# Edge-MLP hidden layer of the in-order convolution run as two 64-row matmuls into two PSUM banks, with the scalar, weight and ramp buffers rearranged to suit

A Trainium2 kernel in raw Bass, reviewed for correctness before it was run.

## The reference

~~~python
import numpy as np
import jax
import jax.numpy as jnp
def _softmax(x, axis=-1):
    return jax.nn.softmax(x, axis=axis)
def _gelu(x):
    return jax.nn.gelu(x, approximate=True)
def _silu(x):
    return jax.nn.silu(x)
def _sigmoid(x):
    return jax.nn.sigmoid(x)
def _layernorm(x, axis=-1, eps=1e-05):
    m = jnp.mean(x, axis=axis, keepdims=True)
    v = jnp.var(x, axis=axis, keepdims=True)
    return (x - m) / jnp.sqrt(v + eps)
def _scatter_add(tgt, idx, src, axis=0):
    return tgt.at[idx].add(src)
def _segment_sum(src, seg, n):
    return jax.ops.segment_sum(src, seg, n)
kernel_name = 'mk_gnn_resnorm_d2_gnn_r8_756aa2'
def setup_inputs(seed: int=0):
    np.random.seed(seed)
    _w = jnp.asarray
    def _rec_inputs():
        import jax
        import jax.numpy as jnp
        _gk = jax.random.key(seed)
        x = -0.0001126 + 1 * jax.random.normal(jax.random.fold_in(_gk, 1), (12500, 256), jnp.float32)
        _s = jax.random.randint(jax.random.fold_in(_gk, 2), (100000,), 0, 12500, jnp.int32)
        _d = jax.random.randint(jax.random.fold_in(_gk, 3), (100000,), 0, 12500, jnp.int32)
        _loop = jnp.arange(12500, dtype=jnp.int32)
        src = jnp.concatenate([_s, _d, _loop])
        dst = jnp.concatenate([_d, _s, _loop])
        _o = jnp.argsort(dst, stable=True)
        src = src[_o]
        dst = dst[_o]
        edge_attr_4 = 0.00117183 + 1.0004 * jax.random.normal(jax.random.fold_in(_gk, 12), (212500, 4), jnp.float32)
        edge_attr_8 = -0.000615933 + 0.999959 * jax.random.normal(jax.random.fold_in(_gk, 13), (212500, 8), jnp.float32)
        node_vec1 = jax.random.uniform(jax.random.fold_in(_gk, 15), (12500, 1), jnp.float32, 0.0, 1)
        return (x, src, dst, edge_attr_4, edge_attr_8, node_vec1)
    x, src, dst, edge_attr_4, edge_attr_8, node_vec1 = _rec_inputs()
    def _L0_gnn_setup():
        import jax, jax.numpy as jnp
        import numpy as np
        import math
        N = 3750
        E = 75000
        MUL = 64
        NES = 8
        FCN = 64
        NUM_NEIGHBORS = 20.0
        SILU_NORM = 1.679
        INV_SQRT3 = 1.0 / math.sqrt(3.0)
        def _split(x):
            return (x[:, :MUL], x[:, MUL:].reshape(-1, MUL, 3))
        key = jax.random.key(seed)
        ks = jax.random.split(key, 16)
        inp = {'node_input': jax.random.normal(ks[0], (N, 4 * MUL), jnp.float32), 'node_attr': jnp.ones((N, 1), jnp.float32), 'edge_src': jax.random.randint(ks[1], (E,), 0, N), 'edge_dst': jax.random.randint(ks[2], (E,), 0, N), 'edge_attr': jax.random.normal(ks[3], (E, 4), jnp.float32), 'edge_scalars': jax.random.normal(ks[4], (E, NES), jnp.float32), 'sc_w0': jax.random.normal(ks[5], (MUL, MUL), jnp.float32), 'sc_w1': jax.random.normal(ks[6], (MUL, MUL), jnp.float32), 'lin1_w0': jax.random.normal(ks[7], (MUL, MUL), jnp.float32), 'lin1_w1': jax.random.normal(ks[8], (MUL, MUL), jnp.float32), 'fc_w1': jax.random.normal(ks[9], (NES, FCN), jnp.float32), 'fc_w2': jax.random.normal(ks[10], (FCN, 4 * MUL), jnp.float32), 'lin2_w00': jax.random.normal(ks[11], (MUL, MUL), jnp.float32), 'lin2_w01': jax.random.normal(ks[12], (MUL, MUL), jnp.float32), 'lin2_w10': jax.random.normal(ks[13], (MUL, MUL), jnp.float32), 'lin2_w11': jax.random.normal(ks[14], (MUL, MUL), jnp.float32)}
        return inp
    _L0_gnn_all = _L0_gnn_setup()
    _L0_gnn_in = {k: v for k, v in _L0_gnn_all.items() if k in ('sc_w0', 'sc_w1', 'lin1_w0', 'lin1_w1', 'fc_w1', 'fc_w2', 'lin2_w00', 'lin2_w01', 'lin2_w10', 'lin2_w11')}
    del _L0_gnn_all
    def _L1_gnn_setup():
        import jax, jax.numpy as jnp
        import numpy as np
        N_NODES = 6250
        N_EDGES = 100000
        IN_CH = 256
        HEADS = 8
        HEAD_DIM = 32
        NEG_SLOPE = 0.2
        LN_EPS = 1e-05
        SOFTMAX_EPS = 1e-16
        key = jax.random.key(seed)
        k1, k2, k3, k4 = jax.random.split(key, 4)
        x = jax.random.normal(k1, (N_NODES, IN_CH), dtype=jnp.float32)
        edge_index = jax.random.randint(k2, (2, N_EDGES), 0, N_NODES, dtype=jnp.int64)
        lin_w = jax.random.normal(k3, (IN_CH, HEADS * HEAD_DIM), dtype=jnp.float32) * (1.0 / np.sqrt(IN_CH))
        att = jax.random.normal(k4, (HEADS, 2 * HEAD_DIM), dtype=jnp.float32) * 0.1
        ln_w = jnp.ones((HEADS * HEAD_DIM,), dtype=jnp.float32)
        ln_b = jnp.zeros((HEADS * HEAD_DIM,), dtype=jnp.float32)
        return {'x': x, 'edge_index': edge_index, 'lin_w': lin_w, 'att': att, 'ln_w': ln_w, 'ln_b': ln_b}
    _L1_gnn_all = _L1_gnn_setup()
    _L1_gnn_in = {k: v for k, v in _L1_gnn_all.items() if k in ('lin_w', 'att', 'ln_w', 'ln_b')}
    del _L1_gnn_all
    return {'x': x, 'src': src, 'dst': dst, 'edge_attr_4': edge_attr_4, 'edge_attr_8': edge_attr_8, 'node_vec1': node_vec1, 'L0_gnn_sc_w0': _L0_gnn_in['sc_w0'], 'L0_gnn_sc_w1': _L0_gnn_in['sc_w1'], 'L0_gnn_lin1_w0': _L0_gnn_in['lin1_w0'], 'L0_gnn_lin1_w1': _L0_gnn_in['lin1_w1'], 'L0_gnn_fc_w1': _L0_gnn_in['fc_w1'], 'L0_gnn_fc_w2': _L0_gnn_in['fc_w2'], 'L0_gnn_lin2_w00': _L0_gnn_in['lin2_w00'], 'L0_gnn_lin2_w01': _L0_gnn_in['lin2_w01'], 'L0_gnn_lin2_w10': _L0_gnn_in['lin2_w10'], 'L0_gnn_lin2_w11': _L0_gnn_in['lin2_w11'], 'L1_gnn_lin_w': _L1_gnn_in['lin_w'], 'L1_gnn_att': _L1_gnn_in['att'], 'L1_gnn_ln_w': _L1_gnn_in['ln_w'], 'L1_gnn_ln_b': _L1_gnn_in['ln_b']}
def reference(x, src, dst, edge_attr_4, edge_attr_8, node_vec1, L0_gnn_sc_w0, L0_gnn_sc_w1, L0_gnn_lin1_w0, L0_gnn_lin1_w1, L0_gnn_fc_w1, L0_gnn_fc_w2, L0_gnn_lin2_w00, L0_gnn_lin2_w01, L0_gnn_lin2_w10, L0_gnn_lin2_w11, L1_gnn_lin_w, L1_gnn_att, L1_gnn_ln_w, L1_gnn_ln_b):
    import jax
    import jax.numpy as jnp
    def _L0_gnn_ref(node_input, node_attr, edge_src, edge_dst, edge_attr, edge_scalars, sc_w0, sc_w1, lin1_w0, lin1_w1, fc_w1, fc_w2, lin2_w00, lin2_w01, lin2_w10, lin2_w11):
        import jax, jax.numpy as jnp
        import numpy as np
        import math
        N = 3750
        E = 75000
        MUL = 64
        NES = 8
        FCN = 64
        NUM_NEIGHBORS = 20.0
        SILU_NORM = 1.679
        INV_SQRT3 = 1.0 / math.sqrt(3.0)
        def _split(x):
            return (x[:, :MUL], x[:, MUL:].reshape(-1, MUL, 3))
        n = node_input.shape[0]
        inv_mul = 1.0 / math.sqrt(MUL)
        x0, x1 = _split(node_input)
        a = node_attr
        s0 = x0 @ sc_w0 * a * inv_mul
        s1 = jnp.einsum('nuc,uv->nvc', x1, sc_w1) * a[:, :, None] * inv_mul
        y0 = x0 @ lin1_w0 * a * inv_mul
        y1 = jnp.einsum('nuc,uv->nvc', x1, lin1_w1) * a[:, :, None] * inv_mul
        h = jax.nn.silu(edge_scalars @ fc_w1 * (1.0 / math.sqrt(NES))) * SILU_NORM
        w = h @ fc_w2 * (1.0 / math.sqrt(FCN))
        w_a, w_b, w_c, w_d = (w[:, :MUL], w[:, MUL:2 * MUL], w[:, 2 * MUL:3 * MUL], w[:, 3 * MUL:])
        xg0 = y0[edge_src]
        xg1 = y1[edge_src]
        ea0 = edge_attr[:, :1]
        ea1 = edge_attr[:, 1:4]
        mid0 = w_a * xg0 * ea0
        mid1 = w_b * jnp.einsum('euc,ec->eu', xg1, ea1) * INV_SQRT3
        mid2 = (w_c * xg0)[:, :, None] * ea1[:, None, :]
        mid3 = (w_d * ea0)[:, :, None] * xg1
        mids = jnp.concatenate([mid0, mid1, mid2.reshape(-1, 3 * MUL), mid3.reshape(-1, 3 * MUL)], axis=1)
        agg = jax.ops.segment_sum(mids, edge_dst, num_segments=n)
        agg = agg * (1.0 / math.sqrt(NUM_NEIGHBORS))
        z0a = agg[:, :MUL]
        z0b = agg[:, MUL:2 * MUL]
        z1a = agg[:, 2 * MUL:5 * MUL].reshape(n, MUL, 3)
        z1b = agg[:, 5 * MUL:].reshape(n, MUL, 3)
        inv2 = 1.0 / math.sqrt(2 * MUL)
        o0 = (z0a @ lin2_w00 + z0b @ lin2_w01) * a * inv2
        o1 = (jnp.einsum('nuc,uv->nvc', z1a, lin2_w10) + jnp.einsum('nuc,uv->nvc', z1b, lin2_w11)) * a[:, :, None] * inv2
        c_s = math.sin(math.pi / 8.0)
        c_x = math.cos(math.pi / 8.0)
        out0 = c_s * s0 + c_x * o0
        out1 = c_s * s1 + c_x * o1
        return jnp.concatenate([out0, out1.reshape(n, 3 * MUL)], axis=1)
    def _L1_gnn_ref(x, edge_index, lin_w, att, ln_w, ln_b):
        import jax, jax.numpy as jnp
        import numpy as np
        N_NODES = 6250
        N_EDGES = 100000
        IN_CH = 256
        HEADS = 8
        HEAD_DIM = 32
        NEG_SLOPE = 0.2
        LN_EPS = 1e-05
        SOFTMAX_EPS = 1e-16
        N = x.shape[0]
        src, dst = (edge_index[0], edge_index[1])
        xp = (x @ lin_w).reshape(N, HEADS, HEAD_DIM)
        att_i, att_j = (att[:, :HEAD_DIM], att[:, HEAD_DIM:])
        a_i = jnp.einsum('nhc,hc->nh', xp, att_i)
        a_j = jnp.einsum('nhc,hc->nh', xp, att_j)
        alpha = a_i[dst] + a_j[src]
        alpha = jnp.where(alpha >= 0, alpha, NEG_SLOPE * alpha)
        amax = jax.ops.segment_max(alpha, dst, num_segments=N)
        amax = jnp.where(jnp.isfinite(amax), amax, 0.0)
        ex = jnp.exp(alpha - amax[dst])
        denom = jax.ops.segment_sum(ex, dst, num_segments=N)
        alpha = ex / (denom[dst] + SOFTMAX_EPS)
        msg = xp[src] * alpha[:, :, None]
        out = jax.ops.segment_sum(msg, dst, num_segments=N)
        out = out.reshape(N, HEADS * HEAD_DIM)
        mu = out.mean(axis=-1, keepdims=True)
        var = ((out - mu) ** 2).mean(axis=-1, keepdims=True)
        out = (out - mu) * jax.lax.rsqrt(var + LN_EPS) * ln_w + ln_b
        out = jax.nn.elu(out)
        return out + x
    edge_index = jnp.stack([src, dst])
    x = _layernorm(x + _L0_gnn_ref(x, node_vec1, src, dst, edge_attr_4, edge_attr_8, L0_gnn_sc_w0, L0_gnn_sc_w1, L0_gnn_lin1_w0, L0_gnn_lin1_w1, L0_gnn_fc_w1, L0_gnn_fc_w2, L0_gnn_lin2_w00, L0_gnn_lin2_w01, L0_gnn_lin2_w10, L0_gnn_lin2_w11), axis=-1)
    x = _layernorm(x + _L1_gnn_ref(x, edge_index, L1_gnn_lin_w, L1_gnn_att, L1_gnn_ln_w, L1_gnn_ln_b), axis=-1)
    return x
_drawn_inputs = setup_inputs
def setup_inputs(seed=0):
    import zlib
    import numpy as np
    out = dict(_drawn_inputs(seed))
    spreads = {'L1_gnn_ln_w': (1.0, 0.2), 'L1_gnn_ln_b': (0.0, 0.1)}
    factors = {}
    for name, (base, spread) in spreads.items():
        noise = np.random.default_rng([zlib.crc32(name.encode()), seed]).standard_normal(out[name].shape)
        drawn = base * np.exp(spread * noise) if base else spread * noise
        out[name] = jnp.asarray(drawn.astype(out[name].dtype))
    for name, factor in factors.items():
        out[name] = (out[name] * factor).astype(out[name].dtype)
    return out
~~~

## The kernel before

This version passed the check below.

Parts that the change does not touch are left out, as marked.

~~~python
import math
from contextlib import ExitStack
import concourse.bass as bass
from concourse import mybir
from concourse.alu_op_type import AluOpType as ALU
F32 = mybir.dt.float32
I32 = mybir.dt.int32
ACT = mybir.ActivationFunctionType
AX = mybir.AxisListType.X
P = 128
NODES = 12500
EDGES = 212500
FEAT = 256
MUL = 64
SCALARS = 8
HEADS = 8
HEAD_DIM = FEAT // HEADS
BATCH = 7
BATCHES = 2 * math.ceil(NODES / P / BATCH / 2)
NODE_TILES = BATCHES * BATCH
NODES_PAD = NODE_TILES * P
TILES = 14
HALF = TILES // 2
GROUP = TILES * P
GROUPS = 2 * math.ceil(EDGES / GROUP / 2)
EDGES_PAD = GROUPS * GROUP
PER_ROW = EDGES_PAD // P
WINDOW = 128
TABLE = NODES_PAD + WINDOW
ROUNDS = math.ceil(NODES_PAD / WINDOW)
ROUND_BLOCK = 14
BANKS = 4
AHEAD = 3
TURN = 4
SUB_TURN = 3
RUN = 3
SUB = RUN * P
ROWS = 32
GROUP_SUBS = 4
SUB_TILES = GROUP_SUBS * RUN
SUB_GROUPS = math.ceil(EDGES / (GROUP_SUBS * SUB))
SUBS = SUB_GROUPS * GROUP_SUBS
FULL_SUBS = math.ceil(EDGES / SUB)
TURN_SUBS = SUB_TURN * GROUP_SUBS
SUB_TURNS = math.ceil(SUB_GROUPS / SUB_TURN)
NODE_PAIR = 2 * P
NODE_PAIRS = NODES_PAD // NODE_PAIR
LOOP_PAIRS = SUB_TURNS - 2
TAIL_PAIRS = NODE_PAIRS - LOOP_PAIRS
SUM_WIDE = 10 * MUL
SUB_META = 6 * GROUP_SUBS * RUN
ATT_GROUPS = math.ceil(EDGES / GROUP)
HIDDEN_AT, COPY_AT, ADD_AT = 7, 1, 4
NEG = -1e30
SILU_NORM = 1.679
LN_EPS = 1e-5
SOFTMAX_EPS = 1e-16
NEG_SLOPE = 0.2
C_S = math.sin(math.pi / 8.0)
C_X = math.cos(math.pi / 8.0)
CONV_SCALE = C_X / math.sqrt(20.0) / math.sqrt(2 * MUL)
SELF_SCALE = C_S / math.sqrt(MUL)
# ... lines 63 to 82 left out
class Phase:
# ... lines 84 to 92 left out
    def sb(self, name, shape, dt=F32):
        return self.stack.enter_context(self.nc.sbuf_tensor(f"{self.name}_{name}", shape, dt))
    def ps(self, name, shape, dt=F32):
        return self.stack.enter_context(self.nc.psum_tensor(f"{self.name}_{name}", shape, dt))
    def sem(self, name):
        owner = self if self.kept is None else self.kept
        s = owner.stack.enter_context(self.nc.semaphore(f"{self.name}_{name}"))
# ... lines 100 to 115 left out
def project_sources(nc, io, c, y, att):
    DEEP = 4
    with Phase(nc, "lin1") as ph:
# ... lines 119 to 129 left out
        NODE_WEIGHTS = 14 + 2 * HEADS
# ... lines 131 to 141 left out
        with nc.Block(no_gpsimd_drain=True) as block:
# ... lines 143 to 262 left out
            def _(pe):
# ... lines 264 to 276 left out
                for s in range(BATCHES):
                    pe.wait_ge(x_in[s % DEEP], 16 * (s // DEEP + 1))
                    for k in range(BATCH):
                        if s > 0:
                            pe.wait_ge(scaled, BATCH * (s - 1) + k + 1)
                        for h in range(2):
                            mm = nc.tensor.matmul(acc[k][:, h * P:(h + 1) * P], xt[:, s % DEEP, h, k], w[:, h, :],
                                                  start=True, stop=True, skip_group_check=True)
                        mm.then_inc(product, 1)
                    if s == 1:
                        spread_starts()
                    if s == BATCHES - 2:
                        pe.wait_ge(node_w_in, 16 * NODE_WEIGHTS)
                        pe.wait_ge(starts_done, 2)
                        for r in range(2):
                            for h in range(2):
                                mm = nc.tensor.matmul(psum_place[:, 2 * HEADS * r:2 * HEADS * (r + 1)],
                                                      w_proj_t[:, h, r * P:(r + 1) * P], w_att[:, h], start=(h == 0),
                                                      stop=(h == 1), skip_group_check=True)
                        mm.then_inc(att_w_done, 1)
            @block.scalar
            def _(act):
                act.wait_ge(factored, 1)
                for s in range(BATCHES):
                    if s >= DEEP:
                        act.wait_ge(y_out[s % DEEP], 16 * (s // DEEP))
                    for k in range(BATCH):
                        act.wait_ge(product, BATCH * s + k + 1)
                        nc.scalar.activation(yb[:, s % DEEP, k], acc[k][:, 0:FEAT], ACT.Copy,
                                             scale=c["factor8"][:, BATCH * s + k:BATCH * s + k + 1]).then_inc(scaled, 1)
                act.wait_ge(att_w_done, 1)
                nc.scalar.activation(c["w_proj"][:, :, FEAT:],
# ... lines 309 to 311 left out
def clear_tables(nc, tables):
    with Phase(nc, "clear") as ph:
        zeros = ph.sb("zeros", [P, 4096])
        zeroed, cleared = ph.sem("zeroed"), ph.sem("cleared")
        with nc.Block() as block:
# ... lines 317 to 320 left out
            def _(pool):
                pool.wait_ge(zeroed, 1)
                n = 0
                for table in tables:
                    rows = table.rearrange("(p r) f -> p (r f)", p=P)
                    width = rows.shape[1]
                    for at in range(0, width, 4096):
                        size = min(4096, width - at)
                        pool.dma_start(rows[:, at:at + size], zeros[:, 0:size]).then_inc(cleared, 16)
                        n += 1
                pool.wait_ge(cleared, 16 * n)
# ... lines 332 to 369 left out
def convolve_edges(nc, io, c, y, sums):
    with Phase(nc, "conv") as ph:
# ... lines 372 to 389 left out
        with nc.Block() as block:
            @block.vector
            def _(dve):
                nc.vector.memset(fc1[:], 0.0).then_inc(zeroed, 1)
                nc.vector.memset(fc2[:], 0.0).then_inc(zeroed, 1)
                nc.vector.memset(es[:], 0.0).then_inc(zeroed, 1)
                dve.wait_ge(weights_in, 16 * 4)
                nc.vector.tensor_scalar(fc2[:], fc2[:], SILU_NORM / math.sqrt(MUL), None,
                                        ALU.mult).then_inc(scaled, 1)
# ... lines 399 to 402 left out
            def _(sp):
                sp.wait_ge(zeroed, 3)
                for h in range(2):
                    sp.dma_start(fc1[h * SCALARS:(h + 1) * SCALARS, h * MUL:(h + 1) * MUL], io["fc_w1"])\
                        .then_inc(weights_in, 16)
                    sp.dma_start(fc2[h * MUL:(h + 1) * MUL, h], io["fc_w2"]).then_inc(weights_in, 16)
                sp.wait_ge(weights_in, 16 * 4)
        with Phase(nc, "conv_r") as rs:
            place = place_windows(nc, c, rs, psum_a[0])
# ... lines 412 to 418 left out
            def one_round():
                place()
                with nc.Block() as block:
                    @block.sync
                    def _(sp):
                        def pair(i, first, last):
                            for b in range(2):
                                g = 2 * i + b
                                if not first:
                                    wait_alone(sp, h_done, g - 1)
                                    wait_alone(sp, ad_done, TILES * (g - 1))
                                    wait_alone(sp, mids_done, TILES * (g - 1))
                                sp.dma_start(ids[:, b], io["ids"][bass.ds(g, 1)].rearrange("o p k -> (o p) k"))\
                                    .then_inc(meta_in[b], 16)
                                sp.dma_start(ea[:, b], io["edge_attr"][bass.ds(g, 1)]
                                             .rearrange("o p k -> (o p) k")).then_inc(meta_in[b], 16)
                                sp.dma_start(es[0:2 * SCALARS, b],
                                             io["edge_scalars_t"][:, bass.ds(g * HALF * P, HALF * P)])\
                                    .then_inc(meta_in[b], 16)
                        in_pairs(sp, GROUPS, pair)
                    @block.gpsimd
                    def _(pool):
# ... lines 441 to 447 left out
                        def pair(i, first, last):
                            for b in range(2):
                                g = 2 * i + b
                                wait_alone(pool, meta_in[b], 48 * (i + 1))
                                for k in range(TILES):
                                    if not first:
# ... lines 454 to 469 left out
                    def _(pe):
                        def hidden(g, b, i, first):
                            pe.wait_ge(meta_in[b], 48 * (i + 1))
                            if not first:
                                pe.wait_ge(silu_done, g)
                            half = HALF * P // 2
                            for q in range(2):
                                mm = nc.tensor.matmul(psum_h[q][:, 0:half], fc1[:],
                                                      es[:, b, q * half:(q + 1) * half], start=True, stop=True)
                            mm.then_inc(h_done, 1)
                        def weigh(g, b, k, t, first):
                            pe.wait_ge(silu_done, g + 1)
                            if not first:
                                pe.wait_ge(mids_done, t - BANKS + 1)
                            nc.tensor.matmul(psum_w[(TILES * b + k) % BANKS][:, 0:4].rearrange("p q f -> p (q f)"),
                                             ht[:, b, k % HALF], fc2[:, k // HALF], start=True, stop=True,
                                             skip_group_check=True).then_inc(w_done, 1)
                        def pair(i, first, last):
                            if first:
# ... lines 489 to 514 left out
                    def _(act):
                        def silu(g, b, first):
                            act.wait_ge(h_done, g + 1)
                            if not first:
                                act.wait_ge(w_done, TILES * (g - 1))
# ... lines 520 to 530 left out
                        def pair(i, first, last):
                            if first:
                                silu(0, 0, True)
                            for b in range(2):
                                g = 2 * i + b
                                for k in range(TILES):
# ... lines 537 to 542 left out
                                    nc.scalar.activation(mids[:, s, 0:4], raw[:, s, 0:4], ACT.Copy,
                                                         scale=ea[:, b, 4 * k:4 * k + 1]).then_inc(ad_done, 1)
                            if last:
                                copy_out(GROUPS - 1, 1, False)
                        in_pairs(act, GROUPS, pair, 2)
                    @block.vector
                    def _(dve):
                        def select(g, b, i, half, first):
                            if half == 0:
                                dve.wait_ge(meta_in[b], 48 * (i + 1))
                                nc.vector.tensor_scalar(rel[:], ids[:, b, TILES:2 * TILES],
                                                        c["start_b"][:, bass.ds(g, 1)], None,
# ... lines 555 to 560 left out
                            nc.vector.tensor_tensor(
                                sel[:, b, part], rel[:, part].unsqueeze(2).to_broadcast(shape),
                                c["ramp"][:].unsqueeze(1).to_broadcast(shape), ALU.is_equal).then_inc(sel_done, 1)
                        def dot_products(g, b, i, half):
                            n = 2 * g + half
# ... lines 566 to 615 left out
                rs.clear()
            rounds(nc, c, one_round)
def in_subs(eng, body, peeled=3):
    in_turns(eng, SUB_GROUPS, SUB_TURN, body, peeled)
def convolve_in_order(nc, io, c, y, sums, x1, xpa, att, kept):
    PAIRS = SUB_TILES // 2
    HALF_PAIRS = PAIRS // 2
    DEPTH = SUB_TILES
    LEAD = 10
    with Phase(nc, "sub", kept) as ph:
        fc1 = ph.sb("fc1", [P, P])
        fc2 = ph.sb("fc2", [P, 4 * MUL])
        es = ph.sb("es", [P, SUB_TURN, PAIRS * P])
        meta = ph.sb("meta", [P, SUB_TURN, SUB_META], I32)
        ids = meta[:, :, 0:2 * SUB_TILES].rearrange("p b (d k) -> p b d k", d=2)
        ea = meta[:, :, 2 * SUB_TILES:].bitcast(F32).rearrange("p b (k f) -> p b k f", f=4)
        ht = ph.sb("ht", [P, SUB_TURN, PAIRS, P])
        xg = ph.sb("xg", [P, SUB_TURN, SUB_TILES, FEAT])
        rel = ph.sb("rel", [P, SUB_TURN, SUB_TILES])
        sel = ph.sb("sel", [P, SUB_TURN, SUB_TILES, 4, ROWS])
        mids = ph.sb("mids", [P, DEPTH, 8, MUL])
        agg_s = ph.sb("agg_s", [P, SUB_TURN, GROUP_SUBS, 4 * MUL])
        start_b = c["sub_start_b"]
        zeros = ph.sb("zeros", [P, SUM_WIDE])
        node_rows = ph.sb("node_rows", [P, TAIL_PAIRS, 2, 5, P])
# ... lines 641 to 645 left out
        node_x = ph.sb("node_x", [P, TAIL_PAIRS, 2, FEAT])
        fold_rows = ph.sb("fold_rows", [P, 2, 2 * P])
        rows_t = ph.sb("rows_t", [P, 2, 4, P])
        pre = ph.sb("pre", [P, 2, FEAT])
        stats = ph.sb("stats", [P, 2, 6])
        mean_var = ph.sb("mean_var", [P, 2, 2])
        std = ph.sb("std", [P, 2])
        rstd = ph.sb("rstd", [P, 2])
        out = ph.sb("out", [P, 2, 2, FEAT])
        out_t = ph.sb("out_t", [P, 2, 2, P])
        proj = ph.sb("proj", [P, 2, 2, FEAT + HEADS])
        proj_a = ph.sb("proj_a", [P, 2, 2, 2 * HEADS])
        psum_h = ph.ps("h", [P, 512])
        psum_w = ph.ps("w", [P, 4, 512])
        psum_a = [ph.ps(f"a{b}", [P, 512]) for b in range(2)]
        psum_own = ph.ps("dve", [P, 512])
        ramp = psum_own[:, 0:ROWS]
        zeroed, weights_in, scaled = ph.sem("zeroed"), ph.sem("weights_in"), ph.sem("scaled")
        set_up = ph.sem("set_up")
        cleared_es = ph.sem("cleared_es")
        meta_in = [ph.sem(f"meta_in{b}") for b in range(SUB_TURN)]
        rows_in = [[ph.sem(f"rows_in{b}_{u}") for u in range(PAIRS)] for b in range(SUB_TURN)]
        h_done, silu_done, w_done = ph.sem("h_done"), ph.sem("silu_done"), ph.sem("w_done")
        rel_done, sel_done, mids_done = ph.sem("rel_done"), ph.sem("sel_done"), ph.sem("mids_done")
        agg_done, evens_summed = ph.sem("agg_done"), ph.sem("evens_summed")
        copied = ph.sem("agg_copied")
        stored = [ph.sem(f"stored{n}") for n in range(2)]
        sums_in = [ph.sem(f"sums_in{n}") for n in range(TAIL_PAIRS)]
        x_in = [ph.sem(f"x_in{n}") for n in range(TAIL_PAIRS)]
        x1_out = [ph.sem(f"x1_out{n}") for n in range(2)]
        proj_out = [ph.sem(f"proj_out{n}") for n in range(2)]
# ... lines 677 to 683 left out
        LAST_SUBS = FULL_SUBS - GROUP_SUBS * (SUB_GROUPS - 1)
        LAST_TILES = LAST_SUBS * RUN
# ... lines 686 to 701 left out
        with nc.Block(no_gpsimd_drain=True) as block:
            @block.sync
            def _(sp):
                def load(g, b, i):
                    if has(i, b, -SUB_TURN):
                        for u in range(PAIRS):
                            wait_alone(sp, rows_in[b][u], 32 * i)
                        wait_alone(sp, sel_done, g - SUB_TURN + 1)
                        wait_alone(sp, h_done, 2 * (g - SUB_TURN + 1))
                    sp.dma_start(meta[:, b], io["sub_meta"][bass.ds(g, 1)].rearrange("o p k -> (o p) k"))\
                        .then_inc(meta_in[b], 16)
                    if is_pair(i, 0):
                        sp.wait_ge(cleared_es, b + 1)
                    sp.dma_start(es[0:2 * SCALARS, b], io["sub_scalars_t"][:, bass.ds(g * PAIRS * P, PAIRS * P)])\
                        .then_inc(meta_in[b], 16)
                starts = [sp.alloc_register(f"sub_start{n}") for n in range(TURN_SUBS)]
                def load_starts(i):
                    sp.load(starts, c["sub_first"][0:1, bass.ds(TURN_SUBS * i, TURN_SUBS)])
                def store(g, b, n):
                    table, landed = sums[n % 2], stored[n % 2]
                    wait_alone(sp, copied, GROUP_SUBS * g + n + 1)
                    wait_alone(sp, landed, stored_of(GROUP_SUBS // 2 * g + n // 2))
                    at = sp.snap(starts[GROUP_SUBS * b + n], min_val=0, max_val=NODES)
                    rows = table[bass.ds(at, ROWS), :]
                    sp.dma_start(rows[:, 0:8 * MUL].rearrange("r (m f) -> m r f", m=4),
                                 agg_s[:, b, n, 0:2 * MUL]).then_inc(landed, 16)
                    sp.dma_start(rows[:, 8 * MUL:], agg_s[0:ROWS, b, n, 2 * MUL:]).then_inc(landed, 16)
                    sp.dma_start(table[bass.ds(at + ROWS, ROWS), :], zeros[0:ROWS]).then_inc(landed, 16)
                def load_x(n, buf, past):
                    if past is not None:
# ... lines 732 to 749 left out
                    sp.dma_start(pair_rows(xpa, n), proj[:, buf].rearrange("p j f -> p (j f)"))\
                        .then_inc(proj_out[buf], 16)
                    sp.dma_start(pair_rows(att, n), proj_a[:, buf].rearrange("p j f -> p (j f)"))\
                        .then_inc(proj_out[buf], 16)
                def weights():
                    for h in range(2):
                        part = slice(h * MUL, (h + 1) * MUL)
                        for to, of, n in ((0, 0, 1), (1, 2, 2), (3, 1, 1)):
                            sp.dma_start(fc2[part, MUL * to:MUL * (to + n)], io["fc_w2"][:, MUL * of:MUL * (of + n)])\
                                .then_inc(weights_in, 16)
                    sp.wait_ge(zeroed, 4)
                    for h in range(2):
                        sp.dma_start(fc1[h * SCALARS:(h + 1) * SCALARS, h * MUL:(h + 1) * MUL], io["fc_w1"])\
                            .then_inc(weights_in, 16)
                    for d in range(2):
                        for at in (0, NODES_PAD - P):
                            sp.dma_start(sums[d][at:at + P, :], zeros[:]).then_inc(stored[d], 16)
                def turn(i):
                    for b in range(SUB_TURN):
                        g = SUB_TURN * i + b
                        for n in range(GROUP_SUBS):
                            if has(i, b, -SUB_TURN):
                                store(g - SUB_TURN, b, n)
                            if n == 0 and has(i, b, 0):
                                load(g, b, i)
                            if n == 0 and b == 0 and is_pair(i, 0):
# ... lines 776 to 797 left out
                        for n in range(2):
                            times = max(t for _, _, _, buf, t in tail if buf == n)
                            sp.wait_ge(x1_out[n], 16 * times)
                            sp.wait_ge(proj_out[n], 32 * times)
                in_subs(sp, turn)
            @block.gpsimd
            def _(pool):
                def turn(i):
                    for b in range(SUB_TURN):
                        g = SUB_TURN * i + b
                        if not has(i, b, 0):
                            break
                        wait_alone(pool, meta_in[b], 32 * (i + 1))
                        for k in range(tiles_of(g)):
                            if k % 2 == 0 and (has(i, b, -1) or k >= LEAD):
                                wait_alone(pool, agg_done, SUB_TILES * g + k - LEAD + 2)
                            nc.gpsimd.indirect_dma_start(xg[:, b, k], None, y,
                                                         bass.IndirectOffsetOnAxis(ids[:, b, 0, k:k + 1], 0))\
                                .then_inc(rows_in[b][k // 2], 16)
                in_subs(pool, turn)
                for b in range(SUB_TURN):
                    for u in range(PAIRS):
                        groups = SUB_GROUPS if 2 * u < LAST_TILES else SUB_GROUPS - 1
                        pool.wait_ge(rows_in[b][u], 32 * len(range(b, groups, SUB_TURN)))
            @block.tensor
            def _(pe):
                def hidden(g, b, i, q, first):
                    if q == 0:
                        pe.wait_ge(meta_in[b], 32 * (i + 1))
                    if not (first and q == 0):
                        pe.wait_ge(silu_done, 2 * g + q)
                    part = slice(q * HALF_PAIRS * P, (q + 1) * HALF_PAIRS * P)
                    nc.tensor.matmul(psum_h[:, 0:HALF_PAIRS * P], fc1[:], es[:, b, part], start=True,
                                     stop=True).then_inc(h_done, 1)
                def weigh(g, b, u, early):
                    n = PAIRS * g + u
                    if u % HALF_PAIRS == 0:
                        pe.wait_ge(silu_done, 2 * g + 1 + u // HALF_PAIRS)
                    if not early:
                        pe.wait_ge(mids_done, 2 * n - 2)
                    for h in range(2):
                        part = slice(h * MUL, (h + 1) * MUL)
                        mm = nc.tensor.matmul(psum_w[:, 2 * (u % 2) + h, 0:4 * MUL], ht[part, b, u], fc2[part],
                                              start=True, stop=True, skip_group_check=True)
                    mm.then_inc(w_done, 1)
                def add_up(g, b, i, k):
                    s, j = k // RUN, k % RUN
# ... lines 845 to 858 left out
                    if k % 2 == 1:
                        mm.then_inc(agg_done, 2)
                    elif j == RUN - 1:
                        mm.then_inc(evens_summed, 1)
                def turn_sums(n, j, buf, bank):
                    pe.wait_ge(folded, 2 * n + j + 1)
                    for q, of in enumerate((node_rows[:, buf, j, 0], fold_rows[:, j, 0:P], fold_rows[:, j, P:],
                                            node_rows[:, buf, j, 4])):
                        mm = nc.tensor.transpose(bank[:, q * P:(q + 1) * P], of, c["ident"][:])
                    mm.then_inc(turned, 1)
                def add_self(n, buf, times, bank):
                    pe.wait_ge(turned_copied, 2 * n + 2)
                    pe.wait_ge(x_in[buf], 32 * times)
                    for j in range(2):
# ... lines 873 to 876 left out
                        for h in range(2):
                            mm = nc.tensor.matmul(z[:, h * P:(h + 1) * P], node_xt[:, buf, h, j], c["w_self"][:, h],
                                                  start=False, stop=True, skip_group_check=True)
                    mm.then_inc(z_done, 1)
                def turn_normed(n, buf, bank):
                    pe.wait_ge(out_done, n + 1)
                    for j in range(2):
                        for h in range(2):
                            mm = nc.tensor.transpose(bank[:, (2 * j + h) * P:(2 * j + h + 1) * P],
                                                     out[:, buf, j, h * P:(h + 1) * P], c["ident"][:])
                    mm.then_inc(t_done, 1)
                def project(n, j, bank):
                    pe.wait_ge(t_copied, n + 1)
                    for h in range(2):
                        mm = nc.tensor.matmul(bank[:, 0:FEAT + 2 * HEADS], out_t[:, j, h], c["w_proj"][:, h],
                                              start=(h == 0), stop=(h == 1), skip_group_check=True)
                    mm.then_inc(p_done, 1)
                def bank_of_hidden(i, b, u, g):
                    if normed_pair(i) and b == 0:
# ... lines 896 to 914 left out
                        pe.wait_ge(silu_done, 2 * g + 4)
                        add_self(i - 1, 0, i, psum_h)
                def free_hidden(i, b):
                    if b == 0 and normed_pair(i):
                        pe.wait_ge(pre_done, i - 1)
                    if b == 1 and normed_pair(i):
                        pe.wait_ge(p_copied, 2 * i - 2)
                    if b == 2 and sums_pair(i):
                        pe.wait_ge(turned_copied, 2 * i)
                def turn(i):
                    if type(i) is int and i == 0:
                        pe.wait_ge(zeroed, 4)
                        pe.wait_ge(weights_in, 16 * 8)
                        hidden(0, 0, 0, 0, True)
                        hidden(0, 0, 0, 1, True)
                        pe.wait_ge(scaled, 2)
                        weigh(0, 0, 0, True)
                        weigh(0, 0, 1, True)
                    for b in range(SUB_TURN):
                        g = SUB_TURN * i + b
                        if not has(i, b, 0):
                            break
                        more = has(i, b, 1)
                        after, after_i = (b + 1) % SUB_TURN, i + (b + 1) // SUB_TURN
                        for u in range(PAIRS):
# ... lines 940 to 970 left out
                            project(n, j, (psum_a[1], psum_h)[j])
                    if e + 1 < TAIL_PAIRS:
                        n, buf, _, _, _ = tail[e + 1]
                        for j in range(2):
                            pe.wait_ge(turned_copied, 2 * n + j - 1)
                            turn_sums(n, j, buf, psum_w[:, j])
            @block.scalar
            def _(act):
                def silu(g, b, q, early):
                    act.wait_ge(h_done, 2 * g + q + 1)
                    if q == 0 and not early:
                        act.wait_ge(w_done, PAIRS * (g - SUB_TURN + 1))
                    nc.scalar.activation(ht[:, b, q * HALF_PAIRS:(q + 1) * HALF_PAIRS].rearrange("f u p -> f (u p)"),
                                         psum_h[:, 0:HALF_PAIRS * P], ACT.Silu, scale=1.0 / math.sqrt(SCALARS))\
                        .then_inc(silu_done, 1)
                def copy_out(g, b, i, s):
                    if s % 2 == 0:
                        act.wait_ge(evens_summed, GROUP_SUBS // 2 * g + s // 2 + 1)
                    else:
                        act.wait_ge(agg_done, SUB_TILES * g + RUN * (s + 1))
                    if s < 2 and has(i, b, -SUB_TURN):
                        act.wait_ge(stored[s], stored_of(GROUP_SUBS // 2 * (g - SUB_TURN + 1)))
                    nc.scalar.activation(agg_s[:, b, s], psum_a[s % 2][:, 0:4 * MUL], ACT.Copy).then_inc(copied, 1)
                def take_sums(n, j, bank, first):
                    act.wait_ge(turned, 2 * n + j + 1)
                    if not first:
# ... lines 997 to 1057 left out
                        root(tail[e][0])
                    if e + 1 < TAIL_PAIRS:
                        for j in range(2):
                            take_sums(tail[e + 1][0], j, psum_w[:, j], False)
            @block.vector
            def _(dve):
                for b in range(SUB_TURN):
                    nc.vector.memset(es[:, b], 0.0).then_inc(cleared_es, 1)
                nc.vector.memset(fc1[:], 0.0).then_inc(zeroed, 1)
                nc.vector.memset(zeros[:], 0.0).then_inc(zeroed, 1)
                for b in range(2):
                    nc.vector.memset(psum_a[b][:], 0.0).then_inc(zeroed, 1)
                nc.vector.tensor_copy(ramp, c["ramp"][:, 0:ROWS]).then_inc(set_up, 1)
                dve.wait_ge(weights_in, 16 * 8)
                nc.vector.tensor_scalar(fc2[:], fc2[:], SILU_NORM / math.sqrt(MUL), None,
                                        ALU.mult).then_inc(scaled, 1)
                dve.wait_ge(scaled, 1)
                nc.vector.tensor_scalar(fc2[:, 3 * MUL:], fc2[:, 3 * MUL:], 1.0 / math.sqrt(3.0), None,
                                        ALU.mult).then_inc(scaled, 1)
                dve.wait_ge(set_up, 1)
                def place(g, b, i):
                    dve.wait_ge(meta_in[b], 32 * (i + 1))
                    shape = [P, GROUP_SUBS, RUN]
                    nc.vector.tensor_tensor(
                        rel[:, b].rearrange("p (s j) -> p s j", j=RUN), ids[:, b, 1].rearrange("p (s j) -> p s j", j=RUN),
                        start_b[:, bass.ds(GROUP_SUBS * g, GROUP_SUBS)].unsqueeze(2).to_broadcast(shape),
                        ALU.subtract).then_inc(rel_done, 1)
                def select(g, b, k):
                    if k == 0:
                        dve.wait_ge(rel_done, g + 1)
                    shape = [P, 4, ROWS]
                    a = nc.vector.scalar_tensor_tensor(
                        out=sel[:, b, k], in0=ramp.unsqueeze(1).to_broadcast(shape), scalar=rel[:, b, k:k + 1],
                        in1=ea[:, b, k].unsqueeze(2).to_broadcast(shape), op0=ALU.is_equal,
# ... lines 1092 to 1202 left out
def end_convolution(nc, io, c, sums, x1, xpa, att, chunks, kept=None):
    loads = 3
    OUT_AT = 5
    TURN = OUT_AT + 1
    TURNED = 4
    PAIR = 2 * BATCH
    with Phase(nc, f"mid{chunks}", kept) as ph:
# ... lines 1210 to 1248 left out
        if chunks == 4:
            with nc.Block() as block:
                @block.sync
                def _(sp):
# ... lines 1253 to 1266 left out
                    with nc.allow_non_contiguous_dma(reason="columns of the attention's block matrix, once"):
                        for h in range(HEADS):
                            at = h * HEAD_DIM % P
                            part = w_att[at:at + HEAD_DIM, h * HEAD_DIM // P, :]
                            sp.dma_start(part[:, h:h + 1], io["att_t"][HEAD_DIM:2 * HEAD_DIM, h:h + 1]).then_inc(w_in, 16)
                            sp.dma_start(part[:, HEADS + h:HEADS + h + 1], io["att_t"][0:HEAD_DIM, h:h + 1])\
                                .then_inc(w_in, 16)
# ... lines 1274 to 1301 left out
        with nc.Block(no_gpsimd_drain=chunks == 5) as block:
# ... lines 1303 to 1336 left out
            def _(pe):
                def pair(i, first, last):
                    def step(t, n, exists):
                        if exists(0):
# ... lines 1341 to 1349 left out
                            for q in range(TURNED):
                                mm = nc.tensor.transpose(psum_s[n % 2][:, q], parts[q], c["ident"][:])
                            mm.then_inc(s_turned, 1)
                        if exists(1):
                            b, j = place_of(n - 1)
# ... lines 1355 to 1371 left out
                            for h in range(2):
                                mm = nc.tensor.matmul(z[:, h * P:(h + 1) * P], xt[:, b, h, j], w_self[:, h],
                                                      start=False, stop=True, skip_group_check=True)
                            mm.then_inc(z_done, 1)
                        if exists(TURN):
                            b, j = place_of(n - TURN)
# ... lines 1378 to 1381 left out
                            for h in range(2):
                                mm = nc.tensor.transpose(psum_t[r][:, h * P:(h + 1) * P],
                                                         out[:, b, j, h * P:(h + 1) * P], c["ident"][:])
                            mm.then_inc(t_done, 1)
                        if exists(TURN + 1):
                            r = (n - TURN - 1) % 2
# ... lines 1388 to 1390 left out
                            for h in range(2):
                                mm = nc.tensor.matmul(psum_p[r][:, 0:FEAT + 2 * HEADS], out_t[:, r, h], w_proj[:, h],
                                                      start=(h == 0), stop=(h == 1))
                            mm.then_inc(p_done, 1)
                    steps(i, first, last, step)
                in_pairs(pe, BATCHES, pair, 2)
# ... lines 1397 to 1616 left out
def attend_edges(nc, io, c, xpa, att, scores, sums):
    with Phase(nc, "att") as ph:
# ... lines 1619 to 1640 left out
        def one_round():
            place()
            with nc.Block() as block:
                @block.sync
                def _(sp):
                    def pair(i, first, last):
                        for b in range(2):
# ... lines 1648 to 1651 left out
                            sp.dma_start(ids[:, b], io["ids"][bass.ds(g, 1)].rearrange("o p k -> (o p) k"))\
                                .then_inc(meta_in[b], 16)
                            sp.dma_start(sc[:, b], scores[bass.ds(g * GROUP, GROUP), :]
                                         .rearrange("(p k) (m h) -> p k m h", p=P, m=2)).then_inc(meta_in[b], 16)
                            at = sp.value_load(c["start_i"][0:1, bass.ds(g, 1)], min_val=0, max_val=NODES_PAD)
                            sp.dma_start(ai[:, b], att[bass.ds(at, WINDOW), HEADS:2 * HEADS]).then_inc(meta_in[b], 16)
                    in_pairs(sp, GROUPS, pair)
                @block.gpsimd
                def _(pool):
# ... lines 1661 to 1667 left out
                    def pair(i, first, last):
                        for b in range(2):
                            g = 2 * i + b
                            wait_alone(pool, meta_in[b], 48 * (i + 1))
                            for k in range(TILES):
                                if not first:
# ... lines 1674 to 1809 left out
def attend_in_order(nc, io, c, xpa, att, x1, out_dram, kept):
    LINE = TILES + 2
    WIDE = FEAT + HEADS
    QUARTS = math.ceil(TILES / 4)
    PARTS = ((0, 4), (4, 8), (8, 11), (11, 14))
# ... lines 1815 to 2539 left out
def gnn(nc, io, out):
    def scratch(name, shape):
        return nc.dram_tensor(name, shape, F32, kind="Internal").ap()
# ... lines 2543 to 2550 left out
    with ExitStack() as ctx:
        def keep(name, shape, dt=F32):
            return ctx.enter_context(nc.sbuf_tensor(name, shape, dt))
# ... lines 2554 to 2643 left out
def kernel(**inputs):
# ... lines 2645 to 2648 left out
    io = {name[3:-5]: nc.dram_tensor(name, v.shape, mybir.dt.from_np(v.dtype), kind="ExternalInput").ap()
          for name, v in arrays.items()}
    out = nc.dram_tensor("out_0_dram", (TABLE, FEAT), F32, kind="ExternalOutput").ap()
# ... lines 2652 to 2655 left out
~~~

## The change

The hidden layer contracts only 16 live rows, so the author splits each 384-column product into two 192-column products on the lower and upper 64 rows of the PE array, each writing its own PSUM bank, so that the two can overlap. The edge scalars and `fc1` are laid out at partitions 0 and 64 accordingly, which also halves the `es` buffer. The second bank comes from dropping the PSUM copy of the ramp, and the selection code now reads the ramp constant from SBUF. Semaphore targets rise to match the extra DMAs.

~~~diff
--- before.py
+++ after.py
@@ -624,9 +624,10 @@
     LEAD = 10
     with Phase(nc, "sub", kept) as ph:
         fc1 = ph.sb("fc1", [P, P])
         fc2 = ph.sb("fc2", [P, 4 * MUL])
-        es = ph.sb("es", [P, SUB_TURN, PAIRS * P])
+        QUARTER = PAIRS * P // 4
+        es = ph.sb("es", [P, SUB_TURN, 2, QUARTER])
         meta = ph.sb("meta", [P, SUB_TURN, SUB_META], I32)
         ids = meta[:, :, 0:2 * SUB_TILES].rearrange("p b (d k) -> p b d k", d=2)
         ea = meta[:, :, 2 * SUB_TILES:].bitcast(F32).rearrange("p b (k f) -> p b k f", f=4)
         ht = ph.sb("ht", [P, SUB_TURN, PAIRS, P])
@@ -654,15 +655,14 @@
         out = ph.sb("out", [P, 2, 2, FEAT])
         out_t = ph.sb("out_t", [P, 2, 2, P])
         proj = ph.sb("proj", [P, 2, 2, FEAT + HEADS])
         proj_a = ph.sb("proj_a", [P, 2, 2, 2 * HEADS])
-        psum_h = ph.ps("h", [P, 512])
+        psum_h2 = ph.ps("h", [P, 2, 512])
+        psum_h = psum_h2[:, 0]
         psum_w = ph.ps("w", [P, 4, 512])
         psum_a = [ph.ps(f"a{b}", [P, 512]) for b in range(2)]
-        psum_own = ph.ps("dve", [P, 512])
-        ramp = psum_own[:, 0:ROWS]
+        ramp = c["ramp"][:, 0:ROWS]
         zeroed, weights_in, scaled = ph.sem("zeroed"), ph.sem("weights_in"), ph.sem("scaled")
-        set_up = ph.sem("set_up")
         cleared_es = ph.sem("cleared_es")
         meta_in = [ph.sem(f"meta_in{b}") for b in range(SUB_TURN)]
         rows_in = [[ph.sem(f"rows_in{b}_{u}") for u in range(PAIRS)] for b in range(SUB_TURN)]
         h_done, silu_done, w_done = ph.sem("h_done"), ph.sem("silu_done"), ph.sem("w_done")
@@ -711,10 +711,12 @@
                     sp.dma_start(meta[:, b], io["sub_meta"][bass.ds(g, 1)].rearrange("o p k -> (o p) k"))\
                         .then_inc(meta_in[b], 16)
                     if is_pair(i, 0):
                         sp.wait_ge(cleared_es, b + 1)
-                    sp.dma_start(es[0:2 * SCALARS, b], io["sub_scalars_t"][:, bass.ds(g * PAIRS * P, PAIRS * P)])\
-                        .then_inc(meta_in[b], 16)
+                    scalars = io["sub_scalars_t"][:, bass.ds(g * PAIRS * P, PAIRS * P)]\
+                        .rearrange("f (q r x) -> r f q x", q=2, r=2)
+                    for r in range(2):
+                        sp.dma_start(es[MUL * r:MUL * r + 2 * SCALARS, b], scalars[r]).then_inc(meta_in[b], 16)
                 starts = [sp.alloc_register(f"sub_start{n}") for n in range(TURN_SUBS)]
                 def load_starts(i):
                     sp.load(starts, c["sub_first"][0:1, bass.ds(TURN_SUBS * i, TURN_SUBS)])
                 def store(g, b, n):
@@ -758,10 +760,12 @@
                             sp.dma_start(fc2[part, MUL * to:MUL * (to + n)], io["fc_w2"][:, MUL * of:MUL * (of + n)])\
                                 .then_inc(weights_in, 16)
                     sp.wait_ge(zeroed, 4)
                     for h in range(2):
-                        sp.dma_start(fc1[h * SCALARS:(h + 1) * SCALARS, h * MUL:(h + 1) * MUL], io["fc_w1"])\
-                            .then_inc(weights_in, 16)
+                        for r in range(2):
+                            at = MUL * r + h * SCALARS
+                            sp.dma_start(fc1[at:at + SCALARS, h * MUL:(h + 1) * MUL], io["fc_w1"])\
+                                .then_inc(weights_in, 16)
                     for d in range(2):
                         for at in (0, NODES_PAD - P):
                             sp.dma_start(sums[d][at:at + P, :], zeros[:]).then_inc(stored[d], 16)
                 def turn(i):
@@ -806,9 +810,9 @@
                     for b in range(SUB_TURN):
                         g = SUB_TURN * i + b
                         if not has(i, b, 0):
                             break
-                        wait_alone(pool, meta_in[b], 32 * (i + 1))
+                        wait_alone(pool, meta_in[b], 48 * (i + 1))
                         for k in range(tiles_of(g)):
                             if k % 2 == 0 and (has(i, b, -1) or k >= LEAD):
                                 wait_alone(pool, agg_done, SUB_TILES * g + k - LEAD + 2)
                             nc.gpsimd.indirect_dma_start(xg[:, b, k], None, y,
@@ -822,14 +826,16 @@
             @block.tensor
             def _(pe):
                 def hidden(g, b, i, q, first):
                     if q == 0:
-                        pe.wait_ge(meta_in[b], 32 * (i + 1))
+                        pe.wait_ge(meta_in[b], 48 * (i + 1))
                     if not (first and q == 0):
                         pe.wait_ge(silu_done, 2 * g + q)
-                    part = slice(q * HALF_PAIRS * P, (q + 1) * HALF_PAIRS * P)
-                    nc.tensor.matmul(psum_h[:, 0:HALF_PAIRS * P], fc1[:], es[:, b, part], start=True,
-                                     stop=True).then_inc(h_done, 1)
+                    for r in range(2):
+                        part = slice(r * MUL, (r + 1) * MUL)
+                        mm = nc.tensor.matmul(psum_h2[:, r, 0:QUARTER], fc1[part], es[part, b, q], start=True,
+                                              stop=True, skip_group_check=True)
+                    mm.then_inc(h_done, 1)
                 def weigh(g, b, u, early):
                     n = PAIRS * g + u
                     if u % HALF_PAIRS == 0:
                         pe.wait_ge(silu_done, 2 * g + 1 + u // HALF_PAIRS)
@@ -923,9 +929,9 @@
                         pe.wait_ge(turned_copied, 2 * i)
                 def turn(i):
                     if type(i) is int and i == 0:
                         pe.wait_ge(zeroed, 4)
-                        pe.wait_ge(weights_in, 16 * 8)
+                        pe.wait_ge(weights_in, 16 * 10)
                         hidden(0, 0, 0, 0, True)
                         hidden(0, 0, 0, 1, True)
                         pe.wait_ge(scaled, 2)
                         weigh(0, 0, 0, True)
@@ -979,10 +985,11 @@
                 def silu(g, b, q, early):
                     act.wait_ge(h_done, 2 * g + q + 1)
                     if q == 0 and not early:
                         act.wait_ge(w_done, PAIRS * (g - SUB_TURN + 1))
-                    nc.scalar.activation(ht[:, b, q * HALF_PAIRS:(q + 1) * HALF_PAIRS].rearrange("f u p -> f (u p)"),
-                                         psum_h[:, 0:HALF_PAIRS * P], ACT.Silu, scale=1.0 / math.sqrt(SCALARS))\
+                    nc.scalar.activation(ht[:, b, q * HALF_PAIRS:(q + 1) * HALF_PAIRS].rearrange("f u p -> f (u p)")
+                                         .rearrange("f (r x) -> f r x", r=2),
+                                         psum_h2[:, :, 0:QUARTER], ACT.Silu, scale=1.0 / math.sqrt(SCALARS))\
                         .then_inc(silu_done, 1)
                 def copy_out(g, b, i, s):
                     if s % 2 == 0:
                         act.wait_ge(evens_summed, GROUP_SUBS // 2 * g + s // 2 + 1)
@@ -1066,18 +1073,16 @@
                 nc.vector.memset(fc1[:], 0.0).then_inc(zeroed, 1)
                 nc.vector.memset(zeros[:], 0.0).then_inc(zeroed, 1)
                 for b in range(2):
                     nc.vector.memset(psum_a[b][:], 0.0).then_inc(zeroed, 1)
-                nc.vector.tensor_copy(ramp, c["ramp"][:, 0:ROWS]).then_inc(set_up, 1)
-                dve.wait_ge(weights_in, 16 * 8)
+                dve.wait_ge(weights_in, 16 * 10)
                 nc.vector.tensor_scalar(fc2[:], fc2[:], SILU_NORM / math.sqrt(MUL), None,
                                         ALU.mult).then_inc(scaled, 1)
                 dve.wait_ge(scaled, 1)
                 nc.vector.tensor_scalar(fc2[:, 3 * MUL:], fc2[:, 3 * MUL:], 1.0 / math.sqrt(3.0), None,
                                         ALU.mult).then_inc(scaled, 1)
-                dve.wait_ge(set_up, 1)
                 def place(g, b, i):
-                    dve.wait_ge(meta_in[b], 32 * (i + 1))
+                    dve.wait_ge(meta_in[b], 48 * (i + 1))
                     shape = [P, GROUP_SUBS, RUN]
                     nc.vector.tensor_tensor(
                         rel[:, b].rearrange("p (s j) -> p s j", j=RUN), ids[:, b, 1].rearrange("p (s j) -> p s j", j=RUN),
                         start_b[:, bass.ds(GROUP_SUBS * g, GROUP_SUBS)].unsqueeze(2).to_broadcast(shape),
~~~

## The check

The check is the build for the chip, then a run in the instruction-level simulator with its race detector on. The run must end, and the outputs must be finite and agree with the reference within bounds. The ways it can end:

A. it passes
B. a data race: two accesses to the same memory (SBUF, PSUM or DRAM) that nothing orders, a PSUM bank conflict among them
C. a semaphore race: a wait that different increments can meet, or an increment or clear that is not ordered with a wait and can change what the wait sees
D. deadlock or hang: instructions wait on each other for ever, whether the build finds the cycle, the simulator stops, or the run times out
E. NaN or inf turns up in an output or on the way
F. wrong values: finite, but they differ from the reference by more than the check allows
G. a read of memory that was never written or still holds another tile's data, or an access out of bounds
H. the build refuses the kernel: no space, an operand or instruction that the hardware rules do not allow, or a check of the builder such as low-precision accumulation
I. the chip stops the program with an error

## The review, before the run

Sizes: `SUB_TILES` = 12, `PAIRS` = 6, `HALF_PAIRS` = 3, so a group has 768 columns. `QUARTER` = 192, and one half `q` is 384 columns, which is two quarters.

**Column order (doubtful until worked out).** `rearrange("f (q r x) -> r f q x", q=2, r=2)` puts source column 384q + 192r + x at `es[64r + f, b, q, x]`. `hidden` multiplies `fc1[part]` by `es[part, b, q]` into `psum_h2[:, r, 0:QUARTER]`. `silu` writes that to column 192r + x of the 384 columns of `ht[:, b, 3q:3q+3]`. The order matches the old one. The DMA shapes are [16, 2, 192] on both sides, with a contiguous last dim.

**Weights.** `at = MUL * r + h * SCALARS` gives rows 0, 8, 64 and 72, with column half `h`. Both 64-row halves hold the same block matrix. Rows 16–63 and 80–127 of `fc1` and `es` are zero from the memsets. The contraction therefore adds only zeros, and nothing unwritten is read.

**`weights_in`.** There are six `fc2` DMAs and now four for `fc1`, which is 160. PE and DVE both wait for `16 * 10`. The `fc1` DMAs follow `sp.wait_ge(zeroed, 4)`, which is met by four memsets that DVE issues before its own wait, so there is no cycle.

**`meta_in[b]`.** Each load makes one meta DMA and two `es` DMAs, 48 in all. Pool, PE and `place` on DVE wait for `48 * (i + 1)`. `ea` is visibly used only in `select`, which follows `place`. A reload waits on `rows_in`, `sel_done` and `h_done`, so every waiter has passed before new increments start. The final value is 48·47 = 2256, far below what `stored` already reaches.

**Reuse of `es`.** Only the `r = 1` matmul increments `h_done`. Matmuls complete in program order, as the Trainium skill says in "TensorE: Matmul & The Clock Gate". `weigh` already relies on this: two row tiles, one increment, and `ht` reused after `w_done`. `h_done` still counts two per group.

**PSUM banks.** The old total was 1 + 4 + 2 + 1 = 8, and the new total is 2 + 4 + 2 = 8. The two row tiles write different banks, so they do not collide. Before each `hidden`, `pe.wait_ge(silu_done, 2 * g + q)` requires every earlier `silu` to be done, and each `silu` reads both banks. Bank 1 has no other visible user. Bank 0 keeps its node work (`add_self`, `project`) behind the unchanged `free_hidden` and `silu_done` waits. Both halves use `start=True` and write every column that `silu` reads.

**`psum_h` as an access pattern.** It is sliced and passed as a bank. `psum_w[:, j]` is already passed that way.

**Matmul legality.** K = 64 at partitions 0 and 64, M = 128, N = 192, fp32. Both operands share a start partition. `weigh` has the same tile shape at the same positions.

**`silu` across banks.** The read is [128, 2, 192] with a 512-element step. "Advanced Engine Details and Errata" in the Trainium skill says trn2 can read several PSUM banks with one instruction.

**Ramp.** `c["ramp"]` is a constant built in an earlier phase. The old code also read it here with no wait. With the copy gone, `set_up` has nothing left to order. `scalar_tensor_tensor` now has two SBUF inputs, both starting at partition 0, so the quadrant hazard does not apply. Sharing the read port with GpSimd costs only time.

**First trip.** `load` waits `cleared_es` before either `es` DMA, and PE sees the memset through `meta_in`. The last turn has one group (139 = 46·3 + 1), and its guards are unchanged.

**Numerics.** The products are the same plus zeros, and no dtype changes.

**Least trusted place.** The dynamic-slice access pattern `scalars`, which is split, permuted and then indexed by `r`, along with the address registers it needs on SP. `scores[bass.ds(...)].rearrange(...)` splits a dynamic dim, and `store` permutes and slices dynamic rows, so each step has a precedent. A leftover use of `psum_own` or of the old counts in code not shown is the other remaining risk.

Chances: A 0.89, B 0.03, C 0.015, D 0.015, E 0.005, F 0.015, G 0.01, H 0.015, I 0.005.

Forecast: A.

## The result

The version passed the check. It also gave the right result on a Trainium2 chip.

## Which parts matter

Each of these was run through the same check:

- the change without its part at lines 762 to 810 (from `sp.dma_start(fc1[h * SCALARS:(h + 1) * SCALARS, h * MUL:(h + 1) * MUL]`) of the kernel before: failed with a semaphore race ("SemaphoreRace: Pool (I-2477) waits for semaphore $133 sub_meta_in0 >= 32, which can be met by SP (I-795) (incremented it to 16), SP (I-797) (incremented it to 32) and also by SP (I-797) (incremented it to 32), SP (I-798) (incremented it to 48): on hardware the wait may pass after either.")
- the change without its part at lines 826 to 831 (from `pe.wait_ge(meta_in[b], 32 * (i + 1))`) of the kernel before: was refused by the build ("IndexError: slice (Some(0), Some(384), None) for dimension 2 is out of range [0, 2] for [128, 3, 2, 192] /   line 619, in in_subs: in_turns(eng, SUB_GROUPS, SUB_TURN, body, peeled) /   line 73, in in_turns: body(i)")

## Why

**Metadata count.** Each trip of `load` now increments `meta_in[b]` three times by 16: once for `meta[:, b]` and once per `r` for `scalars[r]`. The three visible waiters, on Pool, PE and DVE, all ask for `48 * (i + 1)`, the full sum after trip `i`.

On the first trip a waiter left at `32 * (i + 1)` could pass on any two of the three transfers, and on later trips on fewer of that trip's. The first run shows the first-trip case. With lines 762 to 810 as before, Pool's wait for 32 on `sub_meta_in0` was reported as a semaphore race, since different pairs of SP increments can meet it. On hardware Pool could then gather through `ids` before the metadata had landed.

A reload cannot add early increments. It waits on `rows_in`, `sel_done` and `h_done`, which show that Pool, DVE and PE have passed their waits.

**Weight count.** Six `fc2` and four `fc1` transfers give 160, and both waiters ask for `16 * 10`. The same first run also put back the two old `fc1` transfers. By count that leaves 128 against a wait of 160, which would never pass, but the race was reported and no hang was shown. That slip alone was not run.

**Column order and shape.** `"f (q r x) -> r f q x"` sends source column 384q + 192r + x to row half `r`, slot `(q, x)`. The matmul puts it in bank `r` at column `x`, and `silu` writes it back at 192r + x of half `q`. Swapping `q` and `r` inside the parentheses alone would keep every shape, since both sizes are 2, so no shape check would object and the values would be wrong; not run.

The second run put back the old `hidden`. Its 384-wide slice does not fit dimension 2 of `[128, 3, 2, 192]`, and the build refused it. That shows the shape must follow the layout; it says nothing about the banks.

**Zero rows.** Each matmul contracts 64 rows, of which 16 carry data. The memsets of `es[:, b]` and `fc1[:]` supply the rest, and both `es` transfers come after `sp.wait_ge(cleared_es, b + 1)`. Without the memsets the product would read rows that nothing shown in this phase had written; not run.

**Two banks.** The 2 × 192 columns would fit in one bank, yet the code gives each row tile its own: `psum_h2[:, r, 0:QUARTER]`. Different row tiles must not write the same bank and quadrant at once. Dropping `psum_own` pays for the second bank: 2 + 4 + 2 = 8. Both tiles in one bank was not run.

**One increment for two matmuls.** `mm.then_inc(h_done, 1)` stands after the loop over `r`, so it belongs to the `r = 1` matmul. Matmuls finish in program order, so it covers both banks, and `h_done` keeps two per group, as `silu` and `load` count it. An increment inside the loop would double the count, and `silu` would pass early; not run. In the other direction, `pe.wait_ge(silu_done, 2 * g + q)` keeps the next `hidden` off both banks until the previous `silu` has read them.

**Ramp.** `c["ramp"]` was already read at this point by the removed `tensor_copy`, with no wait printed before it. Reading it directly adds no dependency that needs `set_up`.

**Not settled.** The pass and the correct chip result cover the whole. The two runs speak only to the Pool wait and the shape of `hidden`, and the first put back the old `fc1` transfers as well. The PE wait was in the second removed part, but the build stopped before its count mattered. The DVE waits, the bank split, the `silu` read over two banks and the ramp were not tried alone. Nothing shown gives the speed.

## On a chip

A simulator pass alone leaves open whether two row tiles that overlap on silicon finish in issue order, so that one increment on the second covers both; the chip run, which was right, raised no objection. This rests on a skill page: the Trainium skill's "TensorE: Matmul & The Clock Gate" reports that matmuls start and end in program order and that a single increment on the last tile is sound.

## The review in hindsight

The forecast was right. The deciding steps were the counts. "Each load makes one meta DMA and two `es` DMAs, 48 in all", checked against all three visible waiters, is the very point that the first run breaks when Pool's wait goes back to 32.

The column trace through `rearrange`, `hidden` and `silu` was the other step that mattered, because a layout slip there that keeps the shapes would pass every count and give wrong values.

The place named as least trusted, the dynamic-slice pattern `scalars`, gave no trouble. The review supported it by precedent in the same kernel rather than by working out the pattern's build, and it kept the chances of that risk low. The bank split and the single increment were argued soundly, but neither run tests them alone.

## What to carry to other kernels

When one transfer is split into several on the same semaphore, recount the total per trip and raise the target of every waiter on every engine; the run with Pool's old target ended in a semaphore race. When a matmul is split into row tiles, check that tiles which may run together do not write the same PSUM bank and quadrant, and that a single increment stands on the tile issued last. When a buffer's layout changes, trace a general column index (here 384q + 192r + x, since one with q = r would not show a swap) from the DMA pattern through the matmul to the reader, because with equal split sizes a swapped order keeps every shape.
